# A change to a kernel

A Trainium2 kernel in raw Bass. Each change is traced through the code before it is run; then its result is given, and at the end why.

## The inputs

From the reference program:

~~~python
kernel_name = 'mk_gnn_preln_d4_gnn_r32_34ef06'
~~~

The reference program's inputs, by name, type and shape:

~~~text
x: float32 [3125, 256]
src: int32 [53125]
dst: int32 [53125]
edge_attr_4: float32 [53125, 4]
edge_attr_64: float32 [53125, 64]
L0_gnn_gamma: float32 [256]
L0_gnn_beta: float32 [256]
L0_gnn_W1: float32 [256, 256]
L0_gnn_a_src1: float32 [4, 64]
L0_gnn_a_dst1: float32 [4, 64]
L0_gnn_b1: float32 [256]
L0_gnn_W2: float32 [256, 256]
L0_gnn_a_src2: float32 [8, 32]
L0_gnn_a_dst2: float32 [8, 32]
L0_gnn_b2: float32 [256]
L0_gnn_Wu: float32 [512, 256]
L0_gnn_bu: float32 [256]
L1_gnn_mlp_w: float32 [5, 512, 256]
L1_gnn_mlp_b: float32 [5, 256]
L1_gnn_ew1: float32 [5, 1, 128]
L1_gnn_ew2: float32 [5, 3, 128]
L1_gnn_bn_g: float32 [5, 256]
L1_gnn_bn_b: float32 [5, 256]
L2_gnn_W: float32 [256, 256]
L2_gnn_b: float32 [256]
L3_gnn_W1: float32 [256, 576]
L3_gnn_b1: float32 [256]
L3_gnn_W2: float32 [256, 256]
L3_gnn_b2: float32 [256]
L3_gnn_W_ih: float32 [768, 256]
L3_gnn_b_ih: float32 [768]
L3_gnn_W_hh: float32 [768, 256]
L3_gnn_b_hh: float32 [768]
~~~

## The kernel

This version passes the check below. Parts that the changes do not touch are left out, as marked.

~~~python
from contextlib import ExitStack
import numpy as np
import concourse.bass as bass
from concourse import mybir
F32 = mybir.dt.float32
F16 = mybir.dt.float16
BF16 = mybir.dt.bfloat16
I32 = mybir.dt.int32
U32 = mybir.dt.uint32
ALU = mybir.AluOpType
ACT = mybir.ActivationFunctionType
AX = mybir.AxisListType
ET = mybir.EngineType
P = 128
# ... lines 15 to 21 left out
U = 4
GR = 128
NB = 4
S = GR * NB
# ... lines 26 to 75 left out
        self.engine, self.semaphore, self.base, self.n = engine, semaphore, 0, 0
# ... lines 77 to 102 left out
    _, values = nc.values_load_multi_w_load_instructions(
        table[0:1, bass.ds(at, count)], engines=[engine], min_val=0, max_val=top,
        skip_runtime_bounds_check_because="the table is clamped to this range when it is made")
    return values
def program(nc, a, out):
    top = ExitStack()
    with top:
        def sb(name, shape, dt, ctx=top):
            return ctx.enter_context(nc.sbuf_tensor(name, shape, dt))
        def ps(name, shape, dt, ctx):
            return ctx.enter_context(nc.psum_tensor(name, shape, dt))
# ... lines 114 to 134 left out
        iota_bf = sb("iota_bf", [P, P], BF16)
        ident_bf = sb("ident_bf", [P, P], BF16)
# ... lines 137 to 188 left out
        with ExitStack() as ctx:
# ... lines 190 to 198 left out
            hist = ps("hist", [P, NT], F32, ctx)
# ... lines 200 to 203 left out
            with nc.Block() as block:
# ... lines 205 to 225 left out
                def _(dve):
# ... lines 227 to 230 left out
                    o.did(nc.vector.tensor_copy(iota_bf[:], iota_i[:]))
# ... lines 232 to 235 left out
                    o.did(nc.vector.tensor_scalar(ident_bf[:], iota_row[:], pidx[:, 0:1], None, ALU.is_equal))
# ... lines 237 to 242 left out
                    with dve.Fori(0, HJ // HB) as b:
                        with_slot = bass.ds(b % 2, 1)
                        dve.wait_ge(hots_used, b + 1)
                        nc.vector.tensor_tensor(
                            lo_hot[:, with_slot].rearrange("p o j n -> p (o j) n"),
                            iota_bf[0:HP].unsqueeze(1).broadcast_to([HP, HB, P]),
                            lo_f[:, bass.ds(b * HB, HB)].unsqueeze(2).broadcast_to([HP, HB, P]), ALU.is_equal)
                        nc.vector.tensor_tensor(
                            hi_hot[:, with_slot].rearrange("p o j n -> p (o j) n"),
                            iota_bf[0:HP, 0:NT].unsqueeze(1).broadcast_to([HP, HB, NT]),
# ... lines 253 to 331 left out
        with ExitStack() as ctx:
# ... lines 333 to 370 left out
            sums = ps("c_sums", [P, 512], F32, ctx)
            first_all = ps("c_first_all", [P, 512], F32, ctx)
# ... lines 373 to 377 left out
            few = ps("few", [P, 512], F32, ctx)
            turned = [ps(f"turned{i}", [P, 512], F32, ctx) for i in range(4)]
# ... lines 380 to 599 left out
        with ExitStack() as ctx:
# ... lines 601 to 608 left out
            p_zT = [ps(f"p_zT{i}", [P, 2, P], F32, ctx) for i in range(2)]
            p_h = [ps(f"p_h{i}", [P, HD], F32, ctx) for i in range(2)]
            p_s = [ps(f"p_s{i}", [P, 2 * HW], F32, ctx) for i in range(2)]
            p_b = ps("p_b", [1, 1024], F32, ctx)
# ... lines 613 to 735 left out
        with ExitStack() as ctx:
# ... lines 737 to 739 left out
            with ExitStack() as inner:
# ... lines 741 to 752 left out
                hotT = sb("hotT", [P, U, P], F32, inner)
# ... lines 754 to 762 left out
                p_in = ps("p_in", [U * HW, P], F32, inner)
                p_run = ps("p_run", [P, U, HW], F32, inner)
                p_top = ps("p_top", [P, U, HW + 1], F32, inner)
                p_tab = ps("p_tab", [P, U, 2 * HW], F32, inner)
                p_out = [ps(f"p_out{q}", [P, 2, 512], F32, inner) for q in range(2)]
# ... lines 768 to 779 left out
                with nc.Block() as block:
# ... lines 781 to 800 left out
                    def _(act):
                        def indices(g, r):
                            nc.scalar.copy(idx[r][:], src_step[:, bass.ds(g * U, U)]).then_inc(idx_ready, 1)
                        def take_scores(g, r, i):
# ... lines 805 to 807 left out
                            nc.scalar.copy(scores[:].rearrange("p (u h) -> p u h", u=U), slots(r)).then_inc(scores_ready, 1)
# ... lines 809 to 818 left out
                        def node_hot(g, q, n):
# ... lines 820 to 824 left out
                            nc.scalar.activation(hotT[:], apart[:], ACT.Relu, bias=1.0, scale=-1.0).then_inc(hotT_ready, 1)
# ... lines 826 to 902 left out
                    def _(pe):
# ... lines 904 to 923 left out
                        def look_up(g, tile):
# ... lines 925 to 928 left out
                            for u in range(U):
                                m = nc.tensor.matmul(p_tab[:, u, :], hotT[:, u, :],
# ... lines 931 to 1135 left out
            with ExitStack() as inner:
# ... lines 1137 to 1140 left out
                p_val = [ps(f"p_val{v}", [P, 4, P], F32, inner) for v in range(2)]
                p_uni = [ps(f"p_uni{v}", [P, D], F32, inner) for v in range(2)]
# ... lines 1143 to 1147 left out
                p_fold = [ps(f"p_fold{v}", [P, 2 * D], F32, inner) for v in range(3)]
# ... lines 1149 to 1151 left out
                p_feat = ps("p_feat", [4 * NT, P], F32, inner)
# ... lines 1153 to 1156 left out
                with nc.Block() as block:
# ... lines 1158 to 1209 left out
                    def _(act):
                        act.wait_ge(feat_turned, 1)
                        nc.scalar.copy(feat[:, 0, :], p_feat[:]).then_inc(feat_high, 1)
                        act.wait_ge(feat_low, 1)
                        nc.scalar.mul(feat[:, 1, :], feat_rest[:], LO).then_inc(feat_ready, 1)
                        for t in range(NT + 2):
# ... lines 1216 to 1218 left out
                            if t >= 2:
# ... lines 1220 to 1222 left out
                                nc.scalar.copy(valT[:, (t - 2) % 5], p_val[t % 2][:]).then_inc(valT_ready, 1)
                        act.wait_ge(fold_ready, 1)
                        for m in range(2):
                            nc.scalar.copy(folded[:, m, 0:2 * D], p_fold[m][:])
                        nc.scalar.copy(folded[:, :, 2 * D:], p_fold[2][:].rearrange("p (m d) -> p m d", m=2)).then_inc(fold_taken, 1)
                        act.wait_ge(fold_ready, 2)
                        nc.scalar.copy(folded_bias[:, 0:2 * D], p_val[0][0:1].rearrange("p k d -> p (k d)"))
                        nc.scalar.copy(folded_bias[:, 2 * D:], p_val[1][0:1, 0:2].rearrange("p k d -> p (k d)")).then_inc(fold_taken, 1)
# ... lines 1231 to 1268 left out
        with ExitStack() as ctx:
# ... lines 1270 to 1276 left out
            p_hi = [ps(f"p_hi{m}", [P, W], F32, ctx) for m in range(2)]
            p_lo = [ps(f"p_lo{m}", [P, W], F32, ctx) for m in range(2)]
            p_new = [ps(f"p_new{m}", [P, W], F32, ctx) for m in range(2)]
            p_turn = [ps(f"l_p_turn{v}", [P, 2, P], F32, ctx) for v in range(2)]
# ... lines 1281 to 1380 left out
            with nc.Block() as block:
# ... lines 1382 to 1449 left out
                def _(act):
# ... lines 1451 to 1464 left out
                    with act.Fori(0, LAYERS) as l:
                        act.wait_ge(scales_ready, l + 1)
                        norm_piece(0)
                        for t in range(NT + 1):
                            if t % PT == 0 and t // PT + 2 == NT // PT:
                                edge_weights = ewT[:, bass.ds(l, 1)].rearrange("p o k c -> p (o k) c")
                                nc.scalar.copy(hT[:, :, FEAT:FEAT + 4], edge_weights)
# ... lines 1472 to 1551 left out
        with ExitStack() as ctx:
# ... lines 1553 to 1565 left out
            p_turn = [ps(f"g_p_turn{v}", [P, 2, P], F32, ctx) for v in range(2)]
            p_prod = [ps(f"g_p_prod{v}", [P, D], F32, ctx) for v in range(2)]
            p_conv = [ps(f"g_p_conv{v}", [P, 2, D], F32, ctx) for v in range(2)]
# ... lines 1569 to 1580 left out
            with nc.Block() as block:
# ... lines 1582 to 1610 left out
                def _(act):
                    apply_tiles(x_sb, hx, applied)
                    for t in range(NT + 1):
                        if t < NT:
                            act.wait_ge(hw_ready, t + 1)
                            nc.scalar.copy(hw_parts[:, t, 0, :], hx[:, t, :]).then_inc(high_ready, 1)
# ... lines 1617 to 1710 left out
        with ExitStack() as ctx:
# ... lines 1712 to 1718 left out
            with ExitStack() as inner:
                row_parts = sb("row_parts", [P, NT, 3, D], BF16, inner)
                attr_w = sb("attr_w", [P, D], F32, inner)
                with ExitStack() as inmost:
# ... lines 1723 to 1726 left out
                    p_turn = [ps(f"m_p_turn{v}", [P, 2, P], F32, inmost) for v in range(2)]
                    p_parts = [[ps(f"m_p_parts{v}{n}", [P, D], F32, inmost) for n in range(2)] for v in range(2)]
                    applied, turned, taken, products, row_ready, col_ready, col_out, w_zero, high_ready, rest_ready, mid_ready = (
                        sem("m_" + x) for x in ("applied", "turned", "taken", "products", "row_ready", "col_ready", "col_out", "w_zero",
                                                "high_ready", "rest_ready", "mid_ready"))
                    with nc.Block() as block:
                        @block.sync
                        def _(sp):
                            sp.dma_start(node_w[:], a["m_W1T"][0:2 * D].rearrange("(k p) d -> p k d", p=P)).then_inc(m_in, 16)
                            sp.dma_start(m_brow[:], a["m_b1"].partition_broadcast(P)).then_inc(m_in, 16)
                            for half in range(2):
                                sp.dma_start(attr_w[half * ED:(half + 1) * ED, :], a["m_W1T"][2 * D:]).then_inc(m_in, 16)
                            for part in range(5):
                                sp.wait_ge(col_ready, (part + 1) * 5)
                                sp.dma_start(col_dram.rearrange("(t p) d -> p t d", p=P)[:, part * 5:part * 5 + 5, :],
                                             col_part[:, part * 5:part * 5 + 5, :]).then_inc(col_out, 16)
                            sp.wait_ge(col_out, 80)
                            sp.wait_ge(w_zero, 1)
                        @block.gpsimd
                        def _(pool):
                            nc.gpsimd.memset(agg_sum[:], 0.0).then_inc(w_zero, 1)
                        @block.tensor
                        def _(pe):
                            def turn(t):
                                if t >= 2:
                                    pe.wait_ge(taken, t - 1)
                                pe.wait_ge(applied, t + 1)
                                for m in range(2):
                                    k = nc.tensor.transpose(p_turn[t % 2][:, m, :], h3[:, t, m * P:(m + 1) * P], ident[:])
                                k.then_inc(turned, 1)
                            turn(0)
                            pe.wait_ge(m_in, 64)
                            for t in range(NT):
                                if t + 1 < NT:
                                    turn(t + 1)
                                pe.wait_ge(taken, t + 1)
                                if t >= 2:
                                    pe.wait_ge(row_ready, t - 1)
                                    pe.wait_ge(col_ready, t - 1)
                                for n in range(2):
                                    for k in range(2):
                                        r = nc.tensor.matmul(p_parts[t % 2][n][:], h3T[:, k, t * P:(t + 1) * P], node_w[:, 2 * n + k, :],
                                                             start=(k == 0), stop=(k == 1))
                                r.then_inc(products, 1)
                        @block.scalar
                        def _(act):
                            apply_tiles(x_sb, h3, applied)
                            for t in range(NT + 1):
                                if t < NT:
                                    act.wait_ge(products, t + 1)
                                    nc.scalar.copy(col_part[:, t, :], p_parts[t % 2][1][:]).then_inc(col_ready, 1)
                                    act.wait_ge(row_ready, t + 1)
                                    nc.scalar.copy(row_parts[:, t, 0, :], row_f[:, t % 4, :]).then_inc(high_ready, 1)
                                if t >= 1:
                                    act.wait_ge(rest_ready, t)
                                    nc.scalar.copy(row_parts[:, t - 1, 1, :], row_f[:, (t - 1) % 4, :]).then_inc(mid_ready, 1)
                        @block.vector
                        def _(dve):
                            def take(t):
                                dve.wait_ge(turned, t + 1)
                                nc.vector.tensor_copy(h3T[:, :, t * P:(t + 1) * P], p_turn[t % 2][:]).then_inc(taken, 1)
                            take(0)
                            dve.wait_ge(m_in, 64)
                            for t in range(NT + 2):
                                if t + 1 < NT:
                                    take(t + 1)
                                if t < NT:
                                    dve.wait_ge(products, t + 1)
                                    nc.vector.tensor_tensor(row_f[:, t % 4, :], p_parts[t % 2][0][:], m_brow[:], ALU.add).then_inc(row_ready, 1)
                                if 1 <= t <= NT:
                                    dve.wait_ge(high_ready, t)
                                    own = row_f[:, (t - 1) % 4, :]
                                    nc.vector.tensor_tensor(own, own, row_parts[:, t - 1, 0, :], ALU.subtract).then_inc(rest_ready, 1)
                                if t >= 2:
                                    dve.wait_ge(mid_ready, t - 1)
                                    nc.vector.tensor_tensor(row_parts[:, t - 2, 2, :], row_f[:, (t - 2) % 4, :], row_parts[:, t - 2, 1, :], ALU.subtract)
                group_rows = [sb(f"m_group_rows{q}", [P, U, REC], I32, inner) for q in range(4)]
                attrs = [sb(f"m_attrs{q}", [P, U, ED], F32, inner) for q in range(2)]
                ends = [rows[:, :, ED:ED + ENDS] for rows in group_rows]
                idx = [sb(f"m_idx{q}", [P, 4], I32, inner) for q in range(2)]
                col_rows = [sb(f"col_rows{q}", [P, 4, D], F32, inner) for q in range(2)]
                msg = [sb(f"m_msg{q}", [P, 4, D], F32, inner) for q in range(2)]
                turn_hot = [sb(f"turn_hot{q}", [P, 4, P], BF16, inner) for q in range(2)]
                sum_hot = [sb(f"sum_hot{q}", [P, 4, P], F32, inner) for q in range(2)]
# ... lines 1811 to 1817 stand in the diff
                (idx_ready, turn_hot_ready, sum_hot_ready, hotT_ps, attrT_ps, turned_sb, pre_done, pre_added, msg_ready, sums_ready,
                 added, local_ready) = (sem("e_" + x) for x in (
                     "idx_ready", "turn_hot_ready", "sum_hot_ready", "hotT_ps", "attrT_ps", "turned_sb", "pre_done", "pre_added", "msg_ready",
                     "sums_ready", "added", "local_ready"))
                rows_in = [sem(f"e_rows_in{q}") for q in range(2)]
                group_in = [sem(f"e_group_in{q}") for q in range(4)]
                attrs_ready = sem("e_attrs_ready")
                def two_pairs(engine, pair_of):
                    def both(j):
                        pair_of(j * 2, 2, j)
                        pair_of(j * 2 + 1, 0, j + 1)
                    looped(engine, (GL // 2 - 1) // 2, both)
                with nc.Block() as block:
                    @block.sync
                    def _(sp):
                        def load(g, slot):
                            sp.dma_start(group_rows[slot][:], rec_dram[bass.ds(g * (U * P), U * P), :].rearrange("(p u) c -> p u c", u=U)
                                         ).then_inc(group_in[slot], 16)
                        def load_over(g, slot):
                            sp.wait_ge(idx_ready, g - 1)
                            sp.wait_ge(local_ready, g - 1)
                            sp.wait_ge(attrs_ready, g - 1)
                            sp.nop().then_inc(waits_passed, 1)
                            load(g, slot)
                        for g in range(4):
                            load(g, g)
                        with sp.Fori(1, GL // 4) as j:
                            for slot in range(4):
                                load_over(j * 4 + slot, slot)
                        for g in range(GL // 4 * 4, GL):
                            load_over(g, g % 4)
                    @block.gpsimd
                    def _(pool):
                        def gather(g, q):
                            pool.wait_ge(idx_ready, g + 3)
                            pool.wait_ge(pre_added, g + 1)
                            pool.nop().then_inc(waits_passed, 1)
                            for u in range(4):
                                nc.gpsimd.indirect_dma_start(
                                    col_rows[q][:, u, :], None, col_dram,
                                    bass.IndirectOffsetOnAxis(ap=idx[q][:, u:u + 1].bitcast(U32), axis=0)).then_inc(rows_in[q], 16)
                        def pair_of(i):
                            gather(i * 2, 0)
                            gather(i * 2 + 1, 1)
                        looped(pool, GL // 2, pair_of)
# ... lines 1863 to 1874 stand in the diff
                            r.then_inc(hotT_ps, 1)
                        def products(g, q, i, tiles):
                            pe.wait_ge(turned_sb, g + 1)
                            pe.wait_ge(pre_added, g + 1)
                            for v in range(2):
                                for half in range(2):
                                    own = slice(half * ED, (half + 1) * ED)
                                    nc.tensor.matmul(p_pre[q][:, half, v, :], attrT[q][own, v, :], attr_w[own, :],
                                                     start=(v == 0), stop=False, skip_group_check=True)
                            for u in range(4):
                                for n in range(3):
                                    r = nc.tensor.matmul(p_pre[q][:, u % 2, u // 2, :], hotT[q][:, u, :],
                                                         row_parts[:, bass.ds(tiles[u], 1), n, :].rearrange("p o d -> p (o d)"),
                                                         start=False, stop=(u >= 2 and n == 2), skip_group_check=True)
                            r.then_inc(pre_done, 1)
                        def add_up(g, q):
                            pe.wait_ge(msg_ready, g + 1)
                            pe.wait_ge(sum_hot_ready, g + 1)
                            for v in range(2):
                                pe.wait_ge(added, g * 4 + 2 * v + 2)
                                for u in range(2):
                                    r = nc.tensor.matmul(p_sum[v][:, u, :], sum_hot[q][:, 2 * v + u, :], msg[q][:, 2 * v + u, :], start=True, stop=True)
                                r.then_inc(sums_ready, 1)
                        def pair_of(i, slot, n):
                            tiles = read_registers(nc, by_src_table, i * 8 + 4, 8, ET.PE, NT - 1)
                            products(i * 2 + 1, 1, i, tiles[0:4])
                            turn(i * 2 + 2, 0, slot, n)
                            add_up(i * 2, 0)
                            products(i * 2 + 2, 0, i + 1, tiles[4:8])
                            turn(i * 2 + 3, 1, slot + 1, n)
                            add_up(i * 2 + 1, 1)
                        turn(0, 0, 0, 0)
                        products(0, 0, 0, read_registers(nc, by_src_table, 0, 4, ET.PE, NT - 1))
                        turn(1, 1, 1, 0)
                        two_pairs(pe, pair_of)
                        products(GL - 1, 1, GL // 2 - 1, read_registers(nc, by_src_table, SL - 4, 4, ET.PE, NT - 1))
                        add_up(GL - 2, 0)
                        add_up(GL - 1, 1)
                    @block.scalar
                    def _(act):
                        act.nop().then_inc(idx_ready, 2)
                        act.nop().then_inc(attrs_ready, 2)
                        def pack(g, q, slot, n):
                            act.wait_ge(group_in[slot], n * 16 + 16)
                            if not (isinstance(g, int) and g < 2):
                                act.wait_ge(attrT_ps, g + 1)
                            nc.scalar.copy(attrs[q][:], group_rows[slot][:, :, 0:ED].bitcast(F32)).then_inc(attrs_ready, 1)
                        def prepare(g, q, i, slot, n):
                            act.wait_ge(group_in[slot], n * 16 + 16)
                            if i is not None:
                                act.wait_ge(rows_in[q], i * 64)
                            nc.scalar.copy(idx[q][:], ends[slot][:, :, 0:1].rearrange("p u o -> p (u o)")).then_inc(idx_ready, 1)
                            act.wait_ge(attrT_ps, g + 3)
                            if i is not None:
# ... lines 1929 to 1935 stand in the diff
                        def widen_hot(g, q):
                            act.wait_ge(turn_hot_ready, g + 1)
                            if not (isinstance(g, int) and g < 2):
                                act.wait_ge(sums_ready, g * 2 - 2)
                            nc.scalar.copy(sum_hot[q][:], turn_hot[q][:]).then_inc(sum_hot_ready, 1)
                        def pair_of(i, slot, n):
                            finish(i * 2, 0)
                            pack(i * 2 + 2, 0, slot, n)
                            widen_hot(i * 2 + 1, 1)
                            prepare(i * 2 + 2, 0, i + 1, slot, n)
                            finish(i * 2 + 1, 1)
                            pack(i * 2 + 3, 1, slot + 1, n)
                            widen_hot(i * 2 + 2, 0)
                            prepare(i * 2 + 3, 1, i + 1, slot + 1, n)
                        pack(0, 0, 0, 0)
                        pack(1, 1, 1, 0)
                        prepare(0, 0, None, 0, 0)
                        widen_hot(0, 0)
                        prepare(1, 1, None, 1, 0)
                        two_pairs(act, pair_of)
                        finish(GL - 2, 0)
                        widen_hot(GL - 1, 1)
                        finish(GL - 1, 1)
                    @block.vector
                    def _(dve):
                        TT, TS = nc.vector.tensor_tensor, nc.vector.tensor_scalar
                        dve.nop().then_inc(pre_added, 2)
                        dve.nop().then_inc(added, 4)
                        dve.nop().then_inc(local_ready, 2)
                        def choose(g, q, i, slot, n):
                            dve.wait_ge(group_in[slot], n * 16 + 16)
                            if i is not None:
                                dve.wait_ge(sum_hot_ready, g - 1)
                            TT(local[q][:], ends[slot][:, :, 1:2].rearrange("p u o -> p (u o)"), by_src_first[:, bass.ds(g * 4, 4)], ALU.subtract).then_inc(local_ready, 1)
                            dve.wait_ge(local_ready, g + 3)
                            if i is not None:
                                dve.wait_ge(hotT_ps, g - 1)
                            for u in range(4):
                                r = TS(turn_hot[q][:, u, :], iota_bf[:], local[q][:, u:u + 1], None, ALU.is_equal)
                            r.then_inc(turn_hot_ready, 1)
                        def banked(ap):
                            return ap[:].rearrange("p (v h) d -> p h v d", h=2)
                        def sum_parts(g, q, i):
                            dve.wait_ge(rows_in[q], i * 64 + 64)
                            dve.wait_ge(pre_done, g + 1)
                            if not is_first(g):
                                dve.wait_ge(sums_ready, g * 2 - 2)
                            for half in range(2):
                                r = TT(banked(msg[q])[:, half], banked(col_rows[q])[:, half], p_pre[q][:, half], ALU.add)
                            r.then_inc(pre_added, 1)
                        def add_sums(g, q, tiles):
                            for u in range(4):
                                if u % 2 == 0:
                                    dve.wait_ge(sums_ready, g * 2 + u // 2 + 1)
                                dve.wait_ge(added, g * 4 + u + 4)
                                own = agg_sum[:, bass.ds(tiles[u], 1), :].rearrange("p o d -> p (o d)")
                                TT(own, own, p_sum[u // 2][:, u % 2, :], ALU.add).then_inc(added, 1)
                        def work(g, q, i, tiles, slot, n):
                            choose(g + 2, q, i + 1, slot, n)
                            sum_parts(g + 1, 1 - q, i + q)
                            add_sums(g, q, tiles)
                        def pair_of(i, slot, n):
                            tiles = read_registers(nc, by_src_table, i * 8, 8, ET.DVE, NT - 1)
                            work(i * 2, 0, i, tiles[0:4], slot, n)
                            work(i * 2 + 1, 1, i, tiles[4:8], slot + 1, n)
                        choose(0, 0, None, 0, 0)
                        choose(1, 1, None, 1, 0)
                        sum_parts(0, 0, 0)
                        two_pairs(dve, pair_of)
                        tiles = read_registers(nc, by_src_table, SL - 8, 8, ET.DVE, NT - 1)
                        sum_parts(GL - 1, 1, GL // 2 - 1)
                        add_sums(GL - 2, 0, tiles[0:4])
                        add_sums(GL - 1, 1, tiles[4:8])
                        dve.wait_ge(added, SL + 4)
            wi = sb("m_wi", [P, 2, 3 * D], F32, ctx)
            wh = sb("m_wh", [P, 2, 3 * D], F32, ctx)
            b2 = sb("m_b2row", [P, 3 * D], F32, ctx)
            bi = sb("m_bi", [P, 3 * D], F32, ctx)
            bh = sb("m_bh", [P, 3 * D], F32, ctx)
            agg = [sb(f"u_agg{q}", [P, D], F32, ctx) for q in range(2)]
# ... lines 2016 to 2019 left out
            p_t = [ps(f"u_p_t{q}", [P, 2, P], F32, ctx) for q in range(2)]
            p_rz = [ps(f"u_p_rz{q}", [P, 2 * D], F32, ctx) for q in range(2)]
            p_n = [ps(f"u_p_n{q}", [P, 2 * D], F32, ctx) for q in range(2)]
# ... lines 2023 to 2034 left out
            with nc.Block() as block:
# ... lines 2036 to 2082 left out
                def _(act):
                    act.nop().then_inc(gates_ps, 1)
                    act.nop().then_inc(copies, 1)
                    def take_state(t, q):
                        nc.scalar.copy(hslot[q][:], h3T[:, :, bass.ds(t * P, P)]).then_inc(slot_ready, 1)
                    def take_sums(t, q):
                        act.wait_ge(turns, t + 1)
                        nc.scalar.copy(aggT[q][:], p_t[q][:]).then_inc(copies, 1)
# ... lines 2091 to 2175 left out
~~~

## The check

Each version is built for the chip and then run in the instruction-level simulator with its race detector on. The run must end, and the outputs must be finite and agree with the reference within bounds. A version can fail by a data race, a semaphore race, a deadlock, NaN or inf, wrong values, a read of memory that it has not written, or a refusal by the build. The simulator fills memory that was never written with NaN and refuses most reads of bytes that still belong to an earlier tile.

## Change 1, to the kernel above

~~~diff
--- before.py
+++ after.py
@@ -1811,7 +1811,8 @@
                 hotT = [sb(f"m_hotT{q}", [P, 4, P], BF16, inner) for q in range(2)]
                 attrT = [sb(f"attrT{q}", [P, 2, P], F32, inner) for q in range(2)]
                 local = [sb(f"m_local{q}", [P, 4], F32, inner) for q in range(2)]
-                p_hotT = ps("p_hotT", [P, 4, P], BF16, inner)
+                p_hot_bank = ps("p_hot_bank", [P, 8, P], BF16, inner)
+                p_hotT = p_hot_bank[:, 0:4]
                 p_attrT = ps("p_attrT", [P, 2, P], F32, inner)
                 p_pre = [ps(f"p_pre{q}", [P, 2, 2, D], F32, inner) for q in range(2)]
                 p_sum = [ps(f"p_sum{v}", [P, 2, D], F32, inner) for v in range(2)]
@@ -1863,12 +1864,17 @@
                     @block.tensor
                     def _(pe):
                         pe.nop().then_inc(attrT_ps, 2)
+                        def keep_clock(n):
+                            for u in range(n):
+                                nc.tensor.transpose(p_hot_bank[:, 4 + u % 4, :], iota_bf[:], ident_bf[:])
                         def turn(g, q, slot, n):
+                            pe.wait_ge(turned_sb, g)
+                            keep_clock(6)
                             pe.wait_ge(attrs_ready, g + 3)
-                            pe.wait_ge(turned_sb, g)
                             for v in range(2):
                                 r = nc.tensor.transpose(p_attrT[:, v, :], attrs[q][:, 2 * v:2 * v + 2, :].rearrange("p u c -> p (u c)"), ident[:])
                             r.then_inc(attrT_ps, 1)
+                            keep_clock(6)
                             pe.wait_ge(turn_hot_ready, g + 1)
                             for u in range(4):
                                 r = nc.tensor.transpose(p_hotT[:, u, :], turn_hot[q][:, u, :], ident_bf[:])
@@ -1929,7 +1935,7 @@
                                 act.wait_ge(pre_done, g - 1)
                             nc.scalar.copy(attrT[q][:], p_attrT[:])
                             act.wait_ge(hotT_ps, g + 1)
-                            nc.scalar.copy(hotT[q][:], p_hotT[:]).then_inc(turned_sb, 1)
+                            nc.scalar.copy(hotT[q][:], p_hotT).then_inc(turned_sb, 1)
                         def finish(g, q):
                             act.wait_ge(pre_added, g + 3)
                             nc.scalar.activation(msg[q][:], msg[q][:], ACT.Relu).then_inc(msg_ready, 1)
~~~

### Trace

1. The diff, hunk by hunk.
- Hunk 1: `p_hotT` becomes the view `p_hot_bank[:, 0:4]` of a new PSUM tensor `[P, 8, P]` BF16.
- Hunk 2: adds `keep_clock(n)`, transposes of `iota_bf` into `p_hot_bank[:, 4 + u % 4, :]` with no semaphore. `turn` calls it twice with n = 6. `pe.wait_ge(turned_sb, g)` moves ahead of `pe.wait_ge(attrs_ready, g + 3)`.
- Hunk 3: the ScalarE copy reads `p_hotT` instead of `p_hotT[:]`.

2. PSUM space. `p_hot_bank` is 8 × 128 × 2 = 2048 bytes per partition, up from 1024: one whole bank if it starts on a bank boundary. `p_attrT` is 2 × 128 × 4 = 1024 bytes. From `h3[:, t, m * P:(m + 1) * P]` with m in 0..1, D = 256. Each `p_pre` is 2 × 2 × 256 × 4 = 4096 bytes, each `p_sum` 2048. The sum is 2048 + 1024 + 8192 + 4096 = 15360 of 16384 bytes; with each tensor on its own banks, 1 + 1 + 4 + 2 = 8 of 8. Both counts fit. The allocator's alignment rule is not printed.

3. Operands of the new transposes. `iota_bf` and `ident_bf` are `[P, P]` BF16 in SBUF, written by `tensor_copy(iota_bf[:], iota_i[:])` and the `is_equal` into `ident_bf` in the first block. The Trainium skill, PSUM — Partial Sum Buffer, states that a transpose writes its input dtype and lands 2-byte elements correctly for aligned runs of even length. Each output is 128 elements at byte 1024 + 256k, which meets that. Hunk 3 passes an access pattern of shape `[P, 4, P]`, matching `hotT[q]`.

4. The waits. No wait is removed and no increment is added. Swapping two waits that both precede the `p_attrT` transposes leaves their condition unchanged. Does `turned_sb >= g` depend on later TensorE work? It comes from `prepare(g - 1)`, which needs `hotT_ps >= g` from `turn(g - 1)` and `pre_done >= g - 2`, both earlier in the queue. No cycle forms.

5. Filler writes against ScalarE's read of `p_hotT`, same bank. The same skill page warns that two engines on one bank and quadrant collide even at disjoint columns, so the fillers need ordering against that copy.
- The read in `prepare(g)` follows `act.wait_ge(hotT_ps, g + 1)`. That increment sits on the last transpose of `turn(g)`, after all 12 fillers. The Trainium skill, TensorE: Matmul & The Clock Gate, states that matmuls start and end in program order, so the fillers are finished.
- The next fillers, in `turn(g + 1)`, follow `pe.wait_ge(turned_sb, g + 1)`, raised by that copy's own `then_inc(turned_sb, 1)`.
- g = 0: the wait is `>= 0` and no read in this block precedes it. g = 1 waits for 1, the copy of group 0. g = 6 waits for 6, the copy of group 5. The last `turn` is followed only by `products` and `add_up`, which write other tensors.
The moved wait closes this pair on every trip.

6. Filler writes against ScalarE's read of `p_attrT`. The copy `attrT[q] <- p_attrT` starts at `attrT_ps >= g + 3`: for g = 0, the nop's 2 plus 1 from `turn(0)`. The second `keep_clock(6)` issues straight after that increment with no wait, so the two overlap in time on every trip. Is it one bank? If tensors start on bank boundaries, `p_hot_bank` fills one bank and `p_attrT` begins the next. A shared bank needs `p_hot_bank` to start mid-bank; the inner `inmost` tensors are released before it and no other live PSUM tensor is printed in this scope, so it is the first allocation. Its 2048 bytes then put `p_attrT` in the following bank.

7. Filler against filler. For n = 6, u = 0..5 writes slots 4, 5, 6, 7, 4, 5; the second call repeats them. Slots are rewritten with no semaphore between. All are full 128-row transposes on TensorE, ordered as in step 5, so no different row tiles meet in the bank. How the race detector treats such same-engine rewrites is not printed.

8. Values. Nothing reads slots 4 to 7. The fillers clear written-bits only in their own bank, which holds no accumulation; the accumulation groups in `p_pre` lie in other banks. Slots 0 to 3 are fully rewritten by each `turn` before the copy.

9. Weighing. No fault follows from the printed lines. The riskiest new access is the first `keep_clock(6)` writing the bank that ScalarE reads as `p_hotT`, closed by `pe.wait_ge(turned_sb, g)` standing before it. The remaining doubts are the placement in step 6 and the rewrites in step 7, both of the data-race kind. The version is expected to pass.

Verdict before the run: it passes the check (chance of passing: 82 in 100).

### Result

The version passed the check. It also gave the right result on a Trainium2 chip.

## Why change 1 passed

A near version failed with a data race:

~~~text
PsumBankConflict: PSUM bank conflict (core 0): Activation READ(p_attr_bank) and the earlier PE WRITE(p_attr_bank) both use PSUM bank 1, partitions 0-31, and nothing orders them: the earlier instruction is PE instruction #8588 and engine Activation is only synchronized with PE instructions through #8574.
Prior Instruction I-11163 :  PE Matmult out=[dt.float32@p_attr_bank_set+256:[[512, 128], [1, 128]]] in=[dt.bfloat16@iota_bf_set:[[128, 128], [1, 128]], dt.bfloat16@ident_bf_set:[[128, 128], [1, 128]]] start_tensor_calc=True stop_tensor_calc=True tile_size=(128, 128) tile_position=(0, 0) 
[cut]
~~~

From that version to this one (the hunks that bear on the fault; one other is left out):

~~~diff
--- before.py
+++ after.py
@@ -1812,7 +1812,7 @@
                 attrT = [sb(f"attrT{q}", [P, 2, P], F32, inner) for q in range(2)]
                 local = [sb(f"m_local{q}", [P, 4], F32, inner) for q in range(2)]
-                p_hotT = ps("p_hotT", [P, 4, P], BF16, inner)
-                p_attr_bank = ps("p_attr_bank", [P, 4, P], F32, inner)
-                p_attrT, p_spare = p_attr_bank[:, 0:2], p_attr_bank[:, 2:4]
+                p_hot_bank = ps("p_hot_bank", [P, 8, P], BF16, inner)
+                p_hotT = p_hot_bank[:, 0:4]
+                p_attrT = ps("p_attrT", [P, 2, P], F32, inner)
                 p_pre = [ps(f"p_pre{q}", [P, 2, 2, D], F32, inner) for q in range(2)]
                 p_sum = [ps(f"p_sum{v}", [P, 2, D], F32, inner) for v in range(2)]
@@ -1866,12 +1866,14 @@
                         pe.nop().then_inc(attrT_ps, 2)
                         def keep_clock(n):
-                            for _ in range(n):
-                                nc.tensor.matmul(p_spare[:, 0, :], ident_bf[:], iota_bf[:], start=True, stop=True)
+                            for u in range(n):
+                                nc.tensor.transpose(p_hot_bank[:, 4 + u % 4, :], iota_bf[:], ident_bf[:])
                         def turn(g, q, slot, n):
+                            pe.wait_ge(turned_sb, g)
+                            keep_clock(6)
                             pe.wait_ge(attrs_ready, g + 3)
-                            pe.wait_ge(turned_sb, g)
                             for v in range(2):
                                 r = nc.tensor.transpose(p_attrT[:, v, :], attrs[q][:, 2 * v:2 * v + 2, :].rearrange("p u c -> p (u c)"), ident[:])
                             r.then_inc(attrT_ps, 1)
+                            keep_clock(6)
                             pe.wait_ge(turn_hot_ready, g + 1)
                             for u in range(4):
@@ -1903,15 +1905,9 @@
                             tiles = read_registers(nc, by_src_table, i * 8 + 4, 8, ET.PE, NT - 1)
                             products(i * 2 + 1, 1, i, tiles[0:4])
-                            keep_clock(3)
                             turn(i * 2 + 2, 0, slot, n)
-                            keep_clock(3)
                             add_up(i * 2, 0)
-                            keep_clock(3)
                             products(i * 2 + 2, 0, i + 1, tiles[4:8])
-                            keep_clock(3)
                             turn(i * 2 + 3, 1, slot + 1, n)
-                            keep_clock(3)
                             add_up(i * 2 + 1, 1)
-                            keep_clock(3)
                         turn(0, 0, 0, 0)
                         products(0, 0, 0, read_registers(nc, by_src_table, 0, 4, ET.PE, NT - 1))
~~~

The change adds filler transposes into the upper half of the bank that ScalarE reads as `p_hotT`. The rule is the one used in step 5: two engines on one bank and quadrant collide even at different addresses.

Two lines keep the fillers and the read apart. `pe.wait_ge(turned_sb, g)` now stands before the first `keep_clock(6)`, and `turned_sb` is raised by the copy of `p_hotT` itself. That copy follows `act.wait_ge(hotT_ps, g + 1)`, raised by the last transpose of `turn`, after all 12 fillers; matmuls end in program order, as step 5 notes. The second `keep_clock(6)` can overlap the read of `p_attrT`, which is a separate tensor.

The near version wrote its fillers to `p_spare[:, 0, :]`, inside `p_attr_bank`, the bank of `p_attrT`, with `keep_clock(3)` directly after `turn` and no wait on the copy. The message names that pair: the Activation read of `p_attr_bank` and a matmul at `p_attr_bank_set+256`, element 2 × 128, where `p_spare` begins. Activation was synchronized through #8574, likely by a wait on `attrT_ps`; the filler #8588 came later. Without fillers, that bank is written only behind `pe.wait_ge(turned_sb, g)`.

The trace in hindsight. Step 5 decided it, by ordering the fillers against the `p_hotT` read on both sides. Step 6 tested the pair that the near version broke, but rested on the allocator's placement, which is not printed. Its "so the two overlap in time on every trip" is false: nothing orders them, so they can overlap but need not, and ScalarE may reach the copy later, behind the copies ahead of it in its queue, such as the one into `idx[q]`. The result settles both open doubts for the check: no bank conflict between the fillers and the `p_attrT` read, and no report on the rewritten slots 4 to 7. The message fits step 6's layout: the attribute tensor sits in bank 1 there.

To carry over. When filler matmuls or transposes write spare PSUM columns, treat them as writes to the whole bank: for each other engine's read or write of that bank, find what orders the fillers before it (for the `p_hotT` copy here, a wait) and what holds the next fillers until it has completed.
